# Gram matmuls merged into one block late in each tile, gather pacing cut back, and the last even tile written out by hand on TensorE and ScalarE

A Trainium2 kernel in raw Bass, reviewed for correctness before it was run.

## The reference

~~~python
import numpy as np
import jax
import jax.numpy as jnp
def _softmax(x, axis=-1):
    return jax.nn.softmax(x, axis=axis)
def _gelu(x):
    return jax.nn.gelu(x, approximate=True)
def _silu(x):
    return jax.nn.silu(x)
def _sigmoid(x):
    return jax.nn.sigmoid(x)
def _layernorm(x, axis=-1, eps=1e-05):
    m = jnp.mean(x, axis=axis, keepdims=True)
    v = jnp.var(x, axis=axis, keepdims=True)
    return (x - m) / jnp.sqrt(v + eps)
def _scatter_add(tgt, idx, src, axis=0):
    return tgt.at[idx].add(src)
def _segment_sum(src, seg, n):
    return jax.ops.segment_sum(src, seg, n)
kernel_name = 'mk_dlrm_tower_d1_rec_r8_55f27a'
def setup_inputs(seed: int=0):
    np.random.seed(seed)
    _w = jnp.asarray
    def _rec_inputs():
        import jax
        import jax.numpy as jnp
        _tk = jax.random.key(seed)
        ids = jnp.stack([jax.random.randint(jax.random.fold_in(_tk, 200 + f), (2048,), 0, v, jnp.int32) for f, v in enumerate([1000, 1000, 12500, 1000, 1250, 125000, 1250, 12500, 1000, 1250, 12500, 1000, 12500, 1000, 1250, 1000, 1250, 12500, 1000, 12500, 1000, 1250, 12500, 1250, 1000, 1000])], axis=1)
        tbl_0 = 0.05 * jax.random.normal(jax.random.fold_in(_tk, 500 + 0), (1000, 128), jnp.float32)
        tbl_1 = 0.05 * jax.random.normal(jax.random.fold_in(_tk, 500 + 1), (1000, 128), jnp.float32)
        tbl_2 = 0.05 * jax.random.normal(jax.random.fold_in(_tk, 500 + 2), (12500, 128), jnp.float32)
        tbl_3 = 0.05 * jax.random.normal(jax.random.fold_in(_tk, 500 + 3), (1000, 128), jnp.float32)
        tbl_4 = 0.05 * jax.random.normal(jax.random.fold_in(_tk, 500 + 4), (1250, 128), jnp.float32)
        tbl_5 = 0.05 * jax.random.normal(jax.random.fold_in(_tk, 500 + 5), (125000, 128), jnp.float32)
        tbl_6 = 0.05 * jax.random.normal(jax.random.fold_in(_tk, 500 + 6), (1250, 128), jnp.float32)
        tbl_7 = 0.05 * jax.random.normal(jax.random.fold_in(_tk, 500 + 7), (12500, 128), jnp.float32)
        tbl_8 = 0.05 * jax.random.normal(jax.random.fold_in(_tk, 500 + 8), (1000, 128), jnp.float32)
        tbl_9 = 0.05 * jax.random.normal(jax.random.fold_in(_tk, 500 + 9), (1250, 128), jnp.float32)
        tbl_10 = 0.05 * jax.random.normal(jax.random.fold_in(_tk, 500 + 10), (12500, 128), jnp.float32)
        tbl_11 = 0.05 * jax.random.normal(jax.random.fold_in(_tk, 500 + 11), (1000, 128), jnp.float32)
        tbl_12 = 0.05 * jax.random.normal(jax.random.fold_in(_tk, 500 + 12), (12500, 128), jnp.float32)
        tbl_13 = 0.05 * jax.random.normal(jax.random.fold_in(_tk, 500 + 13), (1000, 128), jnp.float32)
        tbl_14 = 0.05 * jax.random.normal(jax.random.fold_in(_tk, 500 + 14), (1250, 128), jnp.float32)
        tbl_15 = 0.05 * jax.random.normal(jax.random.fold_in(_tk, 500 + 15), (1000, 128), jnp.float32)
        tbl_16 = 0.05 * jax.random.normal(jax.random.fold_in(_tk, 500 + 16), (1250, 128), jnp.float32)
        tbl_17 = 0.05 * jax.random.normal(jax.random.fold_in(_tk, 500 + 17), (12500, 128), jnp.float32)
        tbl_18 = 0.05 * jax.random.normal(jax.random.fold_in(_tk, 500 + 18), (1000, 128), jnp.float32)
        tbl_19 = 0.05 * jax.random.normal(jax.random.fold_in(_tk, 500 + 19), (12500, 128), jnp.float32)
        tbl_20 = 0.05 * jax.random.normal(jax.random.fold_in(_tk, 500 + 20), (1000, 128), jnp.float32)
        tbl_21 = 0.05 * jax.random.normal(jax.random.fold_in(_tk, 500 + 21), (1250, 128), jnp.float32)
        tbl_22 = 0.05 * jax.random.normal(jax.random.fold_in(_tk, 500 + 22), (12500, 128), jnp.float32)
        tbl_23 = 0.05 * jax.random.normal(jax.random.fold_in(_tk, 500 + 23), (1250, 128), jnp.float32)
        tbl_24 = 0.05 * jax.random.normal(jax.random.fold_in(_tk, 500 + 24), (1000, 128), jnp.float32)
        tbl_25 = 0.05 * jax.random.normal(jax.random.fold_in(_tk, 500 + 25), (1000, 128), jnp.float32)
        _rk = jax.random.fold_in(_tk, 7)
        r_dense_proj = -0.000520686 + 1.00062 * jax.random.normal(jax.random.fold_in(_rk, 101), (2048, 128), jnp.float32)
        W_top1 = 0.0405887 * jax.random.normal(jax.random.fold_in(_tk, 801), (607, 512), jnp.float32)
        W_top2 = 0.0441942 * jax.random.normal(jax.random.fold_in(_tk, 802), (512, 256), jnp.float32)
        W_top3 = 0.0625 * jax.random.normal(jax.random.fold_in(_tk, 803), (256, 1), jnp.float32)
        b_top1 = jnp.zeros((512,), jnp.float32)
        b_top2 = jnp.zeros((256,), jnp.float32)
        return (r_dense_proj, ids, tbl_0, tbl_1, tbl_2, tbl_3, tbl_4, tbl_5, tbl_6, tbl_7, tbl_8, tbl_9, tbl_10, tbl_11, tbl_12, tbl_13, tbl_14, tbl_15, tbl_16, tbl_17, tbl_18, tbl_19, tbl_20, tbl_21, tbl_22, tbl_23, tbl_24, tbl_25, W_top1, b_top1, W_top2, b_top2, W_top3)
    r_dense_proj, ids, tbl_0, tbl_1, tbl_2, tbl_3, tbl_4, tbl_5, tbl_6, tbl_7, tbl_8, tbl_9, tbl_10, tbl_11, tbl_12, tbl_13, tbl_14, tbl_15, tbl_16, tbl_17, tbl_18, tbl_19, tbl_20, tbl_21, tbl_22, tbl_23, tbl_24, tbl_25, W_top1, b_top1, W_top2, b_top2, W_top3 = _rec_inputs()
    def _L0_rec_setup():
        import jax, jax.numpy as jnp
        import numpy as np
        key = jax.random.key(seed)
        k1, k2 = jax.random.split(key)
        B, N_SPARSE, D = (2048, 26, 128)
        dense_proj = jax.random.normal(k1, (B, D), dtype=jnp.float32)
        sparse_embs = jax.random.normal(k2, (B, N_SPARSE, D), dtype=jnp.float32)
        return {'dense_proj': dense_proj, 'sparse_embs': sparse_embs}
    _L0_rec_all = _L0_rec_setup()
    _L0_rec_in = {k: v for k, v in _L0_rec_all.items() if k in ()}
    del _L0_rec_all
    return {'r_dense_proj': r_dense_proj, 'ids': ids, 'tbl_0': tbl_0, 'tbl_1': tbl_1, 'tbl_2': tbl_2, 'tbl_3': tbl_3, 'tbl_4': tbl_4, 'tbl_5': tbl_5, 'tbl_6': tbl_6, 'tbl_7': tbl_7, 'tbl_8': tbl_8, 'tbl_9': tbl_9, 'tbl_10': tbl_10, 'tbl_11': tbl_11, 'tbl_12': tbl_12, 'tbl_13': tbl_13, 'tbl_14': tbl_14, 'tbl_15': tbl_15, 'tbl_16': tbl_16, 'tbl_17': tbl_17, 'tbl_18': tbl_18, 'tbl_19': tbl_19, 'tbl_20': tbl_20, 'tbl_21': tbl_21, 'tbl_22': tbl_22, 'tbl_23': tbl_23, 'tbl_24': tbl_24, 'tbl_25': tbl_25, 'W_top1': W_top1, 'b_top1': b_top1, 'W_top2': W_top2, 'b_top2': b_top2, 'W_top3': W_top3}
def reference(r_dense_proj, ids, tbl_0, tbl_1, tbl_2, tbl_3, tbl_4, tbl_5, tbl_6, tbl_7, tbl_8, tbl_9, tbl_10, tbl_11, tbl_12, tbl_13, tbl_14, tbl_15, tbl_16, tbl_17, tbl_18, tbl_19, tbl_20, tbl_21, tbl_22, tbl_23, tbl_24, tbl_25, W_top1, b_top1, W_top2, b_top2, W_top3):
    import jax
    import jax.numpy as jnp
    def _L0_rec_ref(dense_proj, sparse_embs):
        import jax, jax.numpy as jnp
        import numpy as np
        all_vecs = jnp.concatenate([dense_proj[:, None, :], sparse_embs], axis=1)
        n = all_vecs.shape[1]
        interactions = jnp.einsum('bnd,bmd->bnm', all_vecs, all_vecs)
        rows, cols = np.triu_indices(n, k=1)
        interact_flat = interactions[:, rows, cols]
        return jnp.concatenate([dense_proj, interact_flat], axis=1)
    e = jnp.stack([tbl_0[ids[:, 0]], tbl_1[ids[:, 1]], tbl_2[ids[:, 2]], tbl_3[ids[:, 3]], tbl_4[ids[:, 4]], tbl_5[ids[:, 5]], tbl_6[ids[:, 6]], tbl_7[ids[:, 7]], tbl_8[ids[:, 8]], tbl_9[ids[:, 9]], tbl_10[ids[:, 10]], tbl_11[ids[:, 11]], tbl_12[ids[:, 12]], tbl_13[ids[:, 13]], tbl_14[ids[:, 14]], tbl_15[ids[:, 15]], tbl_16[ids[:, 16]], tbl_17[ids[:, 17]], tbl_18[ids[:, 18]], tbl_19[ids[:, 19]], tbl_20[ids[:, 20]], tbl_21[ids[:, 21]], tbl_22[ids[:, 22]], tbl_23[ids[:, 23]], tbl_24[ids[:, 24]], tbl_25[ids[:, 25]]], axis=1)
    z = _L0_rec_ref(r_dense_proj, e)
    z = z.reshape(z.shape[0], -1)
    h = jnp.concatenate([z, r_dense_proj], axis=1)
    h = jnp.maximum(h @ W_top1 + b_top1, 0.0)
    h = jnp.maximum(h @ W_top2 + b_top2, 0.0)
    y = h @ W_top3
    return y
_drawn_inputs = setup_inputs
def setup_inputs(seed=0):
    import zlib
    import numpy as np
    out = dict(_drawn_inputs(seed))
    spreads = {'b_top1': (0.0, 0.1), 'b_top2': (0.0, 0.1)}
    factors = {}
    for name, (base, spread) in spreads.items():
        noise = np.random.default_rng([zlib.crc32(name.encode()), seed]).standard_normal(out[name].shape)
        drawn = base * np.exp(spread * noise) if base else spread * noise
        out[name] = jnp.asarray(drawn.astype(out[name].dtype))
    for name, factor in factors.items():
        out[name] = (out[name] * factor).astype(out[name].dtype)
    return out
~~~

## The kernel before

This version passed the check below.

~~~python
from contextlib import ExitStack
import numpy as np
import concourse.bass as bass
from concourse import mybir
F32 = mybir.dt.float32
F32R = mybir.dt.float32r
I32 = mybir.dt.int32
ACT = mybir.ActivationFunctionType
ALU = mybir.AluOpType
P = 128
D = 128
TABLES = 26
VECS = TABLES + 1
LOOKUPS = 10
LOOK_ROWS = 1000
LOOK_K = 125
LOOK_CH = LOOK_ROWS // LOOK_K
UNIT_CH = LOOK_CH // 2
LOAD_K = LOOK_K // 16 * 16
RAWS = 4
SLOTS = 5
HALF_UNITS = LOOKUPS // 2
GATHERS = TABLES - LOOKUPS
ROWS = GATHERS
ROW = 28
HALF = ROW // 2
FOLD = HALF - 1
QUAD = 32
PAIRS = VECS * (VECS - 1) // 2
CHUNKS = 3
CHUNK = PAIRS // CHUNKS
GROUP = 4
GROUPS = GATHERS // GROUP
HALF_GATHERS = GATHERS // 2
HALF_GROUPS = HALF_GATHERS // GROUP
DUOS = LOOKUPS // 2
DUO_BANK = (2, 0, 1, 0, 1)
DUO_BACK = (5, 3, 3, 2, 2)
EARLY = 4
PARTS = 4
GRAM_PARTS = tuple(QUAD * n // PARTS for n in range(PARTS + 1))
H1, H2 = 512, 256
Y_PARTS = P // QUAD
def pair_rows(fields):
    vector = [0] + [1 + f for f in fields]
    rows = []
    for i in range(FOLD):
        for p in range(VECS):
            a, b = (p, i + HALF) if p < i + HALF else (i, p - FOLD)
            a, b = sorted((vector[a], vector[b]))
            rows.append(a * VECS - a * (a + 1) // 2 + b - a - 1)
    return np.array(rows)
def build(nc, dense_rows, ids, look_ids, tables, look_tables, w1_dense, w1_pairs, b1, w2, b2, w3,
          fold_mask, identity, row_numbers, out):
    batch = dense_rows.shape[1]
    tiles = batch // P
    pairs = tiles // 2
    assert tiles % 2 == 0 and pairs >= 3 and len(tables) == GATHERS and GROUPS == 4
    PAIR = 2 * P
    with ExitStack() as ctx:
        def sb(name, shape, dt=F32):
            return ctx.enter_context(nc.sbuf_tensor(name, shape, dt))
        def psum(name, shape):
            return ctx.enter_context(nc.psum_tensor(name, shape, F32))
        def sem(name):
            return ctx.enter_context(nc.semaphore(name))
        ids_sb = sb("ids_sb", [P, tiles, GATHERS], I32)
        vecs = [sb(f"vecs{j}", [P, ROWS, D]) for j in range(2)]
        vecs_both = sb("vecs_T", [D, 2, P, ROW])
        vecs_T = [vecs_both[:, j, :, :] for j in range(2)]
        raw = [sb(f"raw{k}", [P, LOOK_CH * D]) for k in range(RAWS)]
        look_hi = sb("look_hi", [LOOK_K, LOOKUPS, LOOK_CH, D], F32R)
        look_lo = sb("look_lo", [LOOK_K, LOOKUPS, LOOK_CH, D], F32R)
        assert LOOKUPS % 2 == 0 and LOOKUPS % SLOTS == 0
        STEP_IDS = LOOKUPS // 2
        step_ids = [sb(f"step_ids{a}", [P, STEP_IDS, PAIR], I32) for a in range(2)]
        onehot = sb("onehot", [LOOK_K, SLOTS, UNIT_CH, PAIR], F32R)
        looked = sb("looked", [D, LOOKUPS, PAIR])
        row_no = sb("row_no", [P, LOOK_CH])
        gram_rows = sb("gram_rows", [P, 2, FOLD, QUAD])
        pair_rows_sb = sb("pair_rows_sb", [P, PAIRS])
        block_ip = pair_rows_sb[:, :].rearrange("p (i m) -> p i m", i=FOLD)
        dense_new = sb("dense_new", [D, PAIR])
        dense_T = sb("dense_T", [D, PAIR])
        pairs_T = sb("pairs_T", [P, CHUNKS, PAIR])
        h1_T = raw[3][:, 0:H1 // P * PAIR].rearrange("p (c b) -> p c b", c=H1 // P)
        h2_T = raw[0][:, 0:H2 // P * PAIR].rearrange("p (c b) -> p c b", c=H2 // P)
        y_rows = raw[1][:, 0:PAIR // Y_PARTS]
        w1_sb = sb("w1_sb", [P, 1 + CHUNKS, H1])
        w2_sb = sb("w2_sb", [P, H1 // P, H2])
        b2_sb = sb("b2_sb", [P, H2 // P])
        w3_sb = sb("w3_sb", [P, H2 // P, QUAD])
        ident = sb("ident", [P, P])
        mask = sb("mask", [P, FOLD, FOLD], I32)
        look_odd = psum("look_odd", [D, 512])
        vec_act = [psum(f"vec_act{j}", [P, GROUP, P]) for j in range(2)]
        gram = psum("gram", [P, QUAD, QUAD])
        small = psum("small", [P, 512])
        hid1 = psum("hid1", [P, 2, PAIR])
        look_bank = psum("look_ps", [D, 512])
        hid1_bank = hid1[:, :, :].rearrange("p o b -> p (o b)")
        look_ps = [look_bank[:, :], look_odd[:, :], hid1_bank]
        pairs_ps = small[:, 0:CHUNKS * P].rearrange("p (c b) -> p c b", c=CHUNKS)
        hid2 = hid1
        y_ps = small[:, 0:PAIR // Y_PARTS]
        pairs_end = look_bank[:, 0:CHUNKS * P].rearrange("p (c b) -> p c b", c=CHUNKS)
        gram_banks = gram[:, :, :].rearrange("p g n -> p (g n)")
        vec_banks = [bank[:, :, :].rearrange("p v b -> p (v b)") for bank in vec_act]
        hid1_end = [look_bank[:, 0:PAIR], gram_banks[:, 0:PAIR], gram_banks[:, 512:512 + PAIR], vec_banks[0][:, 0:PAIR]]
        hid2_end = [small[:, 0:PAIR], vec_banks[1][:, 0:PAIR]]
        y_ends = [hid1[:, 0, 0:PAIR // Y_PARTS], look_odd[:, 0:PAIR // Y_PARTS]]
        def raw_table(f):
            return raw[f % RAWS][0:LOOK_K, :].rearrange("p (c d) -> p c d", c=LOOK_CH)
        w1_dense_raw = raw[LOOKUPS % RAWS][:, 0:2 * H1].rearrange("p (c n) -> p c n", c=2)
        ids_in = sem("ids_in")
        dense_new_in, dense_in = sem("dense_new_in"), sem("dense_in")
        gathered = [[sem(f"gathered{j}_{h}") for h in range(2)] for j in range(2)]
        first_ids_in = sem("first_ids_in")
        step_ids_in = [sem(f"step_ids_in{a}") for a in range(2)]
        table_in = [sem(f"table_in{n}") for n in range(LOOKUPS)]
        table_high, table_split = sem("table_high"), sem("table_split")
        w1_dense_in = sem("w1_dense_in")
        onehot_made, onehot_used, looked_up = sem("onehot_made"), sem("onehot_used"), sem("looked_up")
        early_merged, late_merged = sem("early_merged"), sem("late_merged")
        gather_begun, fold_begun = sem("gather_begun"), sem("fold_begun")
        gram_half0, gram_half1 = sem("gram_half0"), sem("gram_half1")
        ident_in, weights_in, mask_in, row_no_in = sem("ident_in"), sem("weights_in"), sem("mask_in"), sem("row_no_in")
        dve_set, w1d_summed = sem("dve_set"), sem("w1d_summed")
        turned, copied = sem("turned"), sem("copied")
        dense_placed = sem("dense_placed")
        gram_ready, gram_turned = sem("gram_ready"), sem("gram_turned")
        half_turned, half_copied, folded = sem("half_turned"), sem("half_copied"), sem("folded")
        pairs_ready, pairs_copied = sem("pairs_ready"), sem("pairs_copied")
        h1_ready, h1_copied = sem("h1_ready"), sem("h1_copied")
        h2_ready, h2_copied = sem("h2_ready"), sem("h2_copied")
        y_ready, y_copied, y_out = sem("y_ready"), sem("y_copied"), sem("y_out")
        def at(n):
            return bass.ds(n * P, P)
        def positive(n):
            return not isinstance(n, int) or n > 0
        FIRST_TURN, SECOND_TURN = 4, 4
        def q_bank(j, q):
            return q % 2
        def units(a):
            return [(i, (a * LOOKUPS + i) // 2, (a * LOOKUPS + i) % 2) for i in range(LOOKUPS)]
        with nc.Block() as block:
            @block.sync
            def _(sp):
                def load_dense_new(pair):
                    if positive(pair):
                        sp.wait_ge(dense_placed, 2 * pair)
                    sp.dma_start(dense_new[:, :], dense_rows[:, bass.ds(pair * PAIR, PAIR)]).then_inc(dense_new_in, 16)
                def load_dense(pair):
                    if positive(pair):
                        sp.wait_ge(h1_ready, 2 * pair)
                    sp.dma_start(dense_T[:, :], dense_rows[:, bass.ds(pair * PAIR, PAIR)]).then_inc(dense_in, 16)
                def load_step(s, a, pair, tables=slice(0, STEP_IDS), loaded=None):
                    if positive(s - 1):
                        sp.wait_ge(onehot_made, LOOKUPS * (s - 1))
                    count = (tables.stop - tables.start) * PAIR
                    src = look_ids[a, bass.ds(pair * STEP_IDS * PAIR + tables.start * PAIR, count)]
                    sp.dma_start(step_ids[a][:, tables, :].rearrange("p f b -> p (f b)"),
                                 src.unsqueeze(0).broadcast_to([P, count])).then_inc(loaded or step_ids_in[a], 16)
                def load_table(f):
                    if f >= RAWS:
                        sp.wait_ge(table_split, f - RAWS + 1)
                    src = look_tables[f].rearrange("(p c) d -> p c d", c=LOOK_CH)
                    for rows in (slice(0, LOAD_K), slice(LOAD_K, LOOK_K)):
                        sp.dma_start(raw_table(f)[rows], src[rows]).then_inc(table_in[f], 16)
                def load_weight(dst, src):
                    sp.dma_start(dst, src).then_inc(weights_in, 16)
                sp.dma_start(ids_sb[:, :, :], ids).then_inc(ids_in, 16)
                sp.dma_start(row_no[:, :], row_numbers).then_inc(row_no_in, 16)
                load_step(0, 0, 0, slice(0, 1), first_ids_in)
                load_table(0)
                load_step(0, 0, 0, slice(1, STEP_IDS))
                load_table(1)
                sp.dma_start(ident[:, :], identity).then_inc(ident_in, 16)
                load_dense_new(0)
                load_table(2)
                load_step(1, 1, 0)
                load_table(3)
                for f in range(4, LOOKUPS):
                    load_table(f)
                load_dense(0)
                load_step(2, 0, 1)
                sp.dma_start(mask[:, :, :].rearrange("p i q -> p (i q)"), fold_mask).then_inc(mask_in, 16)
                load_weight(b2_sb[:, :], b2)
                load_weight(w3_sb[:, :, :].rearrange("p c n -> p (c n)"), w3)
                load_weight(w1_sb[0:CHUNK, 1:3, :], w1_pairs[0:2 * CHUNK, :].rearrange("(c k) n -> k c n", k=CHUNK))
                load_weight(w1_sb[0:CHUNK, 3, :], w1_pairs[2 * CHUNK:3 * CHUNK, :])
                load_weight(w1_sb[CHUNK:CHUNK + 1, 3, :], b1)
                load_weight(w2_sb[:, :, :], w2.rearrange("(c k) n -> k c n", k=P))
                sp.wait_ge(table_split, LOOKUPS - RAWS + 1)
                sp.dma_start(w1_dense_raw, w1_dense.rearrange("(c k) n -> k c n", k=D)).then_inc(w1_dense_in, 16)
                load_step(3, 1, 1)
                load_dense_new(1)
                with sp.Fori(2, pairs) as r:
                    load_step(2 * r, 0, r)
                    load_step(2 * r + 1, 1, r)
                    load_dense(r - 1)
                    load_dense_new(r)
                load_dense(pairs - 1)
                sp.wait_ge(y_out, 16 * (pairs + 1))
            @block.gpsimd
            def _(pool):
                def gather(t):
                    j = t % 2
                    if t >= 2:
                        pool.wait_ge(turned, GROUPS * (t - 1))
                        if t >= 3:
                            pool.wait_ge(gram_half1, t - 2)
                        pool.sem_inc(gather_begun, 1)
                    for k in range(GATHERS):
                        if k % HALF_GATHERS == 0 and t < 2 and t + k > 0:
                            pool.wait_ge(onehot_used, SLOTS * (2 * t + k // HALF_GATHERS))
                            pool.sem_inc(gather_begun, 1)
                        if k == HALF_GATHERS and t >= 2:
                            pool.wait_ge(gram_half0, t - 1)
                            pool.sem_inc(gather_begun, 1)
                        nc.gpsimd.indirect_dma_start(
                            out=vecs[j][:, k, :], out_offset=None, in_=tables[k],
                            in_offset=bass.IndirectOffsetOnAxis(ap=ids_sb[:, t, k:k + 1], axis=0),
                        ).then_inc(gathered[j][k // HALF_GATHERS], 16)
                pool.wait_ge(ids_in, 16)
                for t in range(tiles):
                    gather(t)
            @block.tensor
            def _(pe):
                def turn_group(t, j, q):
                    n = GROUPS * t + q
                    if positive(n - 1):
                        pe.wait_ge(copied, n - 1)
                    for v in range(GROUP):
                        last = nc.tensor.transpose(vec_act[q_bank(j, q)][:, v, :], vecs[j][:, q * GROUP + v, :],
                                                   ident[:, :])
                    last.then_inc(turned, 1)
                def rows_in(j, pair, half):
                    pe.wait_ge(gathered[j][half], 16 * HALF_GATHERS * (pair + 1))
                def turn_half(t, j, pair, half):
                    rows_in(j, pair, half)
                    for q in range(HALF_GROUPS) if half == 0 else range(HALF_GROUPS, GROUPS):
                        turn_group(t, j, q)
                def look_up(s, a, pair, i):
                    _, f, half = units(a)[i]
                    duo = f // 2
                    bank = look_ps[DUO_BANK[duo]][:, f % 2 * PAIR:(f % 2 + 1) * PAIR]
                    if isinstance(pair, int) and pair == 0 and half == 0:
                        pe.wait_ge(table_split, f + 1)
                    pe.wait_ge(onehot_made, LOOKUPS * s + i + 1)
                    if half == 0 and f % 2 == 0 and positive(DUOS * pair + duo + 1 - DUO_BACK[duo]):
                        pe.wait_ge(looked_up, DUOS * pair + duo + 1 - DUO_BACK[duo])
                    if half == 0 and f == 0 and positive(pair - 2):
                        pe.wait_ge(h2_copied, pair - 1)
                    for c in range(UNIT_CH):
                        ch = half * UNIT_CH + c
                        nc.tensor.matmul(bank, look_hi[:, f, ch, :], onehot[:, i % SLOTS, c, :],
                                         start=ch == 0, stop=False)
                        last = nc.tensor.matmul(bank, look_lo[:, f, ch, :], onehot[:, i % SLOTS, c, :],
                                                start=False, stop=ch == LOOK_CH - 1)
                    last.then_inc(onehot_used, 1)
                def pairs_out(t, j, pair, bank=pairs_ps):
                    pe.wait_ge(folded, t + 1)
                    if positive(t):
                        pe.wait_ge(pairs_copied, t)
                    if j == 0 and positive(pair - 1):
                        pe.wait_ge(y_copied, pair)
                    for c in range(CHUNKS):
                        last = nc.tensor.transpose(
                            bank[0:CHUNK, c, :],
                            pair_rows_sb[:, c * CHUNK:(c + 1) * CHUNK], ident[:, :])
                    last.then_inc(pairs_ready, 1)
                def layer1_operands(o):
                    cols = slice(o * P, (o + 1) * P)
                    operands = [(w1_sb[:, 0, cols], dense_T[:, :])]
                    for c in range(CHUNKS):
                        k = CHUNK + (c == CHUNKS - 1)
                        operands.append((w1_sb[0:k, 1 + c, cols], pairs_T[0:k, c, :]))
                    return operands
                def layer2_operand(o, c):
                    return w2_sb[:, c, o * P:(o + 1) * P], h1_T[:, c, :]
                def layer1(m, half, look=True):
                    if half == 0:
                        pe.wait_ge(pairs_copied, 2 * m + 2)
                        pe.wait_ge(dense_in, 16 * (m + 1))
                        if positive(m):
                            pe.wait_ge(h2_copied, m + 1)
                        if look:
                            pe.wait_ge(looked_up, DUOS * (m + 2) + 1)
                    if half == 1:
                        pe.wait_ge(h1_copied, 2 * m + 1)
                    for o in range(2):
                        for c, operand in enumerate(layer1_operands(2 * half + o)):
                            last = nc.tensor.matmul(hid1[:, o, :], *operand, start=c == 0, stop=c == CHUNKS)
                    last.then_inc(h1_ready, 1)
                def layer2(m):
                    pe.wait_ge(h1_copied, 2 * m + 2)
                    for o in range(H2 // P):
                        for c in range(H1 // P):
                            last = nc.tensor.matmul(hid2[:, o, :], *layer2_operand(o, c),
                                                    start=c == 0, stop=c == H1 // P - 1)
                    last.then_inc(h2_ready, 1)
                def layer3_parts(bank):
                    for c in range(H2 // P):
                        for g in range(Y_PARTS):
                            last = nc.tensor.matmul(bank[g * QUAD:(g + 1) * QUAD, :], w3_sb[:, c, :],
                                                    h2_T[:, c, g * PAIR // Y_PARTS:(g + 1) * PAIR // Y_PARTS],
                                                    start=c == 0, stop=c == H2 // P - 1)
                    return last
                def layer3(m, bank=y_ps):
                    pe.wait_ge(h2_copied, m + 2)
                    if bank is y_ps:
                        pe.wait_ge(pairs_copied, 2 * m + 3)
                    layer3_parts(bank).then_inc(y_ready, 1)
                def gram_part(j, part):
                    for g in range(GRAM_PARTS[part], GRAM_PARTS[part + 1]):
                        for s in range(P // QUAD):
                            v = vecs_T[j][:, s * QUAD + g, :]
                            last = nc.tensor.matmul(
                                gram[s * QUAD:s * QUAD + VECS, g, 0:2 * FOLD], v[:, 0:VECS],
                                v.rearrange("d (h n) -> d h n", h=2)[:, :, 0:FOLD], start=True, stop=True)
                    return last
                def wait_for_vecs(t, j, pair):
                    pe.wait_ge(copied, GROUPS * (t + 1))
                    pe.wait_ge(dense_placed, t + 1)
                    if j == 0:
                        pe.wait_ge(looked_up, DUOS * (pair + 1))
                        if positive(pair):
                            pe.wait_ge(early_merged, pair)
                    elif positive(pair):
                        pe.wait_ge(late_merged, 2 * pair)
                    if positive(t):
                        pe.wait_ge(gram_turned, t)
                def gram_first(t, j, pair):
                    wait_for_vecs(t, j, pair)
                    gram_part(j, 0).then_inc(gram_half0, 1)
                    gram_part(j, 1)
                def gram_second(j):
                    gram_part(j, 2).then_inc(gram_half1, 1)
                    gram_part(j, 3).then_inc(gram_ready, 1)
                def tile(t, j, pair, first=False, mlp=True, look=True):
                    n, k, ahead = t + 1, 1 - j, pair + j
                    def unit(i):
                        if look:
                            look_up(t + 2, j, pair + 1, i)
                    if mlp and j == 1:
                        layer1(pair - 1, 1)
                    rows_in(k, ahead, 0)
                    unit(0)
                    turn_group(n, k, 0)
                    unit(1)
                    turn_group(n, k, 1)
                    if not first:
                        pairs_out(t - 1, j, pair)
                    unit(2)
                    unit(3)
                    unit(4)
                    gram_first(t, j, pair)
                    if mlp and j == 1:
                        layer2(pair - 1)
                    unit(5)
                    rows_in(k, ahead, 1)
                    turn_group(n, k, 2)
                    unit(6)
                    turn_group(n, k, 3)
                    unit(7)
                    if mlp and j == 0:
                        layer1(pair - 1, 0, look)
                    unit(8)
                    unit(9)
                    gram_second(j)
                    if mlp and j == 1:
                        layer3(pair - 1)
                pe.wait_ge(ident_in, 16)
                pe.wait_ge(dve_set, 3)
                for i in range(LOOKUPS):
                    if i == FIRST_TURN:
                        turn_half(0, 0, 0, 0)
                    look_up(0, 0, 0, i)
                for i in range(LOOKUPS):
                    if i == SECOND_TURN:
                        turn_half(0, 0, 0, 1)
                    look_up(1, 1, 0, i)
                tile(0, 0, 0, first=True, mlp=False)
                tile(1, 1, 0, mlp=False)
                pe.wait_ge(w1d_summed, 1)
                pe.wait_ge(weights_in, 6 * 16)
                with pe.Fori(1, pairs - 1) as r:
                    tile(2 * r, 0, r)
                    tile(2 * r + 1, 1, r)
                last = tiles - 1
                tile(last - 1, 0, pairs - 1, look=False)
                layer1(pairs - 2, 1)
                gram_first(last, 1, pairs - 1)
                gram_second(1)
                pairs_out(last - 1, 1, pairs - 1, bank=pairs_end)
                layer2(pairs - 2)
                pairs_out(last, 1, pairs)
                pe.wait_ge(dense_in, 16 * pairs)
                pe.wait_ge(gram_turned, tiles)
                pe.wait_ge(pairs_copied, last)
                end_ops = [layer1_operands(o) for o in range(H1 // P)]
                for o in range(H1 // P):
                    nc.tensor.matmul(hid1_end[o], *end_ops[o][0], start=True, stop=False)
                layer3(pairs - 2, y_ends[0])
                pe.wait_ge(pairs_copied, tiles)
                for o in range(H1 // P):
                    for c in range(1, 1 + CHUNKS):
                        end = nc.tensor.matmul(hid1_end[o], *end_ops[o][c], start=False, stop=c == CHUNKS)
                    end.then_inc(h1_ready, 1)
                pe.wait_ge(y_copied, pairs)
                for c, o in ((0, 0), (0, 1), (1, 0), (1, 1), (2, 0), (3, 0), (2, 1), (3, 1)):
                    if o == 0:
                        pe.wait_ge(h1_copied, 2 * (pairs - 1) + c + 1)
                    end = nc.tensor.matmul(hid2_end[o], *layer2_operand(o, c), start=c == 0, stop=c == H1 // P - 1)
                    if c == H1 // P - 1:
                        end.then_inc(h2_ready, 1)
                pe.wait_ge(h2_copied, pairs + 2)
                layer3_parts(y_ends[1]).then_inc(y_ready, 1)
            def copy_group(engine_copy, bank, j, q):
                lo = 1 + q * GROUP
                return engine_copy(vecs_T[j][:, :, lo:lo + GROUP], bank[:, :, :].rearrange("d v b -> d b v"))
            @block.vector
            def _(dve):
                def turn(t):
                    dve.wait_ge(gram_ready, t + 1)
                    nc.vector.transpose(gram_rows[:, :, :, :].rearrange("p h n m -> p (h n m)"),
                                        gram[:, :, 0:2 * FOLD].rearrange("p g n -> p n g")).then_inc(gram_turned, 1)
                    dve.wait_ge(gram_turned, t + 1)
                    if positive(t):
                        dve.wait_ge(pairs_ready, t)
                    nc.vector.tensor_copy(block_ip, gram_rows[:, 1, :, 0:VECS]).then_inc(half_copied, 1)
                    dve.wait_ge(half_copied, t + 1)
                    dve.sem_inc(fold_begun, 1)
                    nc.vector.copy_predicated(block_ip[:, :, HALF:VECS], mask[:, :, :],
                                              gram_rows[:, 0, :, 1:HALF]).then_inc(folded, 1)
                def make_unit(s, a, i, f, half):
                    if positive(LOOKUPS * s + i + 1 - SLOTS):
                        dve.wait_ge(onehot_used, LOOKUPS * s + i + 1 - SLOTS)
                    for c in range(UNIT_CH):
                        ch = half * UNIT_CH + c
                        last = nc.vector.tensor_scalar(
                            onehot[:, i % SLOTS, c, :], step_ids[a][0:LOOK_K, f - a * LOOKUPS // 2, :],
                            row_no[0:LOOK_K, ch:ch + 1], None, ALU.is_equal)
                    last.then_inc(onehot_made, 1)
                def take_low(f):
                    dve.wait_ge(table_high, f + 1)
                    nc.vector.tensor_tensor(look_lo[:, f, :, :], raw_table(f), look_hi[:, f, :, :].bitcast(F32),
                                            ALU.subtract).then_inc(table_split, 1)
                def tile(t, j, pair, first=False, look=True):
                    made = units(j)
                    def unit(i):
                        if look:
                            make_unit(t + 2, j, *made[i])
                    if look:
                        dve.wait_ge(step_ids_in[j], 16 * (pair + 2))
                    for i in range(HALF_UNITS):
                        unit(i)
                    if not first:
                        turn(t - 1)
                    for i in range(HALF_UNITS, LOOKUPS):
                        unit(i)
                nc.vector.memset(gram[:, 0:16, :], 0.0).then_inc(dve_set, 1)
                nc.vector.memset(gram[:, 16:32, :], 0.0).then_inc(dve_set, 1)
                nc.vector.memset(pairs_T[96:P, CHUNKS - 1, :], 1.0).then_inc(dve_set, 1)
                dve.wait_ge(row_no_in, 16)
                dve.wait_ge(first_ids_in, 16)
                for s in range(2):
                    for i, f, half in units(s):
                        if i == 2 * (1 - s):
                            dve.wait_ge(step_ids_in[s], 16)
                        make_unit(s, s, i, f, half)
                        if half == 1:
                            take_low(f)
                tile(0, 0, 0, first=True)
                dve.wait_ge(mask_in, 16)
                tile(1, 1, 0)
                dve.wait_ge(w1_dense_in, 16)
                nc.vector.tensor_tensor(w1_sb[:, 0, :], w1_dense_raw[:, 0, :], w1_dense_raw[:, 1, :],
                                        ALU.add).then_inc(w1d_summed, 1)
                with dve.Fori(1, pairs - 1) as r:
                    tile(2 * r, 0, r)
                    tile(2 * r + 1, 1, r)
                last = tiles - 1
                turn(last - 2)
                turn(last - 1)
                def turn_half(h):
                    return nc.vector.transpose(gram_rows[:, h, :, :].rearrange("p n m -> p (n m)"),
                                               gram[:, :, h * FOLD:(h + 1) * FOLD].rearrange("p g n -> p n g"))
                dve.wait_ge(gram_ready, tiles)
                dve.wait_ge(folded, last)
                turn_half(1).then_inc(half_turned, 1)
                turn_half(0).then_inc(gram_turned, 1)
                dve.wait_ge(gram_turned, tiles)
                dve.wait_ge(half_copied, tiles)
                dve.sem_inc(fold_begun, 1)
                nc.vector.copy_predicated(block_ip[:, :, HALF:VECS], mask[:, :, :],
                                          gram_rows[:, 0, :, 1:HALF]).then_inc(folded, 1)
            @block.scalar
            def _(act):
                def copy(t, j, q):
                    act.wait_ge(turned, GROUPS * t + q + 1)
                    copy_group(nc.scalar.copy, vec_act[q_bank(j, q)], j, q).then_inc(copied, 1)
                def place_dense(t, j, pair):
                    act.wait_ge(dense_new_in, 16 * (pair + 1))
                    nc.scalar.copy(vecs_T[j][:, :, 0], dense_new[:, j * P:(j + 1) * P]).then_inc(dense_placed, 1)
                def copy_pairs(t, j, bank=pairs_ps):
                    act.wait_ge(pairs_ready, t + 1)
                    nc.scalar.copy(pairs_T[0:CHUNK, :, j * P:(j + 1) * P], bank[0:CHUNK, :, :]).then_inc(pairs_copied, 1)
                def relu1(m, half):
                    act.wait_ge(h1_ready, 2 * m + half + 1)
                    nc.scalar.activation(h1_T[:, 2 * half:2 * half + 2, :], hid1[:, :, :], ACT.Relu).then_inc(h1_copied, 1)
                def relu2(m):
                    act.wait_ge(h2_ready, m + 1)
                    nc.scalar.activation(h2_T[:, 0, :], hid2[:, 0, :], ACT.Relu, bias=b2_sb[:, 0:1])
                    nc.scalar.activation(h2_T[:, 1, :], hid2[:, 1, :], ACT.Relu,
                                         bias=b2_sb[:, 1:2]).then_inc(h2_copied, 1)
                def result(m, bank=y_ps):
                    act.wait_ge(y_ready, m + 1)
                    act.wait_ge(y_out, 16 * (m + 1))
                    nc.scalar.copy(y_rows, bank).then_inc(y_copied, 1)
                    act.wait_ge(y_copied, m + 2)
                    act.dma_start(out[bass.ds(m * Y_PARTS, Y_PARTS), :], y_rows[0:P:QUAD, :]).then_inc(y_out, 16)
                def take_looked(s, a, pair, i):
                    _, f, half = units(a)[i]
                    if half == 0 or f % 2 == 0:
                        return
                    duo, lo = f // 2, f - 1
                    bank = look_ps[DUO_BANK[duo]]
                    tables = bank.rearrange("d (v j b) -> d v j b", v=2, j=2)
                    act.wait_ge(onehot_used, LOOKUPS * s + i + 1)
                    if isinstance(pair, int) and pair == 0:
                        nc.scalar.copy(vecs_both[:, :, :, 1 + ROWS + lo:1 + ROWS + f + 1].rearrange("d j b v -> d v j b"),
                                       tables).then_inc(looked_up, 1)
                    elif f < EARLY:
                        if f == 1 and positive(pair - 1):
                            act.wait_ge(early_merged, pair - 1)
                            act.wait_ge(late_merged, 2 * pair - 3)
                        nc.scalar.copy(looked[:, lo:f + 1, :].rearrange("d v b -> d (v b)"), bank).then_inc(looked_up, 1)
                    else:
                        if f == EARLY + 1 and positive(pair - 1):
                            act.wait_ge(late_merged, 2 * (pair - 1))
                        nc.scalar.copy(vecs_T[0][:, :, 1 + ROWS + lo:1 + ROWS + f + 1].rearrange("d b v -> d v b"),
                                       tables[:, :, 0, :])
                        nc.scalar.copy(looked[:, lo:f + 1, P:PAIR], tables[:, :, 1, :]).then_inc(looked_up, 1)
                def merge(j, pair, early):
                    fs = slice(0, EARLY) if early else slice(EARLY, LOOKUPS)
                    act.wait_ge(looked_up, DUOS * pair + fs.stop // 2)
                    done = early_merged if j == 0 else late_merged
                    nc.scalar.copy(vecs_T[j][:, :, 1 + ROWS + fs.start:1 + ROWS + fs.stop].rearrange("d b v -> d v b"),
                                   looked[:, fs, j * P:(j + 1) * P]).then_inc(done, 1)
                def tile(t, j, pair, first=False, mlp=True, look=True):
                    n, k = t + 1, 1 - j
                    def unit(i):
                        if look:
                            take_looked(t + 2, j, pair + 1, i)
                    if mlp and j == 1:
                        relu1(pair - 1, 1)
                    copy(n, k, 0)
                    copy(n, k, 1)
                    if not first:
                        copy_pairs(t - 1, 1 - j)
                    place_dense(n, k, pair + j)
                    if j == 0 and not first:
                        merge(1, pair, True)
                    if j == 1:
                        merge(0, pair + 1, True)
                    unit(1)
                    unit(3)
                    copy(n, k, 2)
                    unit(5)
                    copy(n, k, 3)
                    if j == 0 and not first:
                        merge(1, pair, False)
                    unit(7)
                    if mlp and j == 0:
                        relu1(pair - 1, 0)
                    if mlp and j == 1:
                        relu2(pair - 1)
                    unit(9)
                    if mlp and j == 1:
                        result(pair - 1)
                def take_high(f):
                    act.wait_ge(table_in[f], 2 * 16)
                    nc.scalar.copy(look_hi[:, f, :, :], raw_table(f)).then_inc(table_high, 1)
                act.sem_inc(y_out, 16)
                act.sem_inc(h2_copied, 1)
                act.sem_inc(y_copied, 1)
                ahead = LOOKUPS // 2
                for k in range(ahead):
                    take_high(k)
                for s in range(2):
                    for i, f, half in units(s):
                        if s == 0 and i == FIRST_TURN:
                            for q in range(HALF_GROUPS):
                                copy(0, 0, q)
                            place_dense(0, 0, 0)
                        if s == 1 and i == SECOND_TURN:
                            for q in range(HALF_GROUPS, GROUPS):
                                copy(0, 0, q)
                        take_looked(s, s, 0, i)
                        if half == 1 and f + ahead < LOOKUPS:
                            take_high(f + ahead)
                tile(0, 0, 0, first=True, mlp=False)
                act.wait_ge(dve_set, 3)
                act.wait_ge(weights_in, 6 * 16)
                tile(1, 1, 0, mlp=False)
                with act.Fori(1, pairs - 1) as r:
                    tile(2 * r, 0, r)
                    tile(2 * r + 1, 1, r)
                last = tiles - 1
                tile(last - 1, 0, pairs - 1, look=False)
                relu1(pairs - 2, 1)
                copy_pairs(last - 1, 0, pairs_end)
                act.wait_ge(half_turned, 1)
                act.wait_ge(pairs_ready, last)
                nc.scalar.copy(block_ip, gram_rows[:, 1, :, 0:VECS]).then_inc(half_copied, 1)
                relu2(pairs - 2)
                copy_pairs(last, 1)
                result(pairs - 2, y_ends[0])
                for o in range(H1 // P):
                    act.wait_ge(h1_ready, 2 * (pairs - 1) + o + 1)
                    nc.scalar.activation(h1_T[:, o, :], hid1_end[o], ACT.Relu).then_inc(h1_copied, 1)
                for o in range(H2 // P):
                    act.wait_ge(h2_ready, pairs - 1 + o + 1)
                    nc.scalar.activation(h2_T[:, o, :], hid2_end[o], ACT.Relu, bias=b2_sb[:, o:o + 1]).then_inc(h2_copied, 1)
                result(pairs - 1, y_ends[1])
def kernel(**inputs):
    import concourse.bacc as bacc
    from concourse.bass_utils import run_bass_kernel_spmd
    nc = bacc.Bacc("TRN2", target_bir_lowering=False, num_devices=1)
    w1 = np.asarray(inputs["W_top1"])
    dense = np.ascontiguousarray(np.asarray(inputs["r_dense_proj"]).T)
    ids = np.asarray(inputs["ids"])
    small = [f for f in range(TABLES) if inputs[f"tbl_{f}"].shape[0] == LOOK_ROWS][:LOOKUPS]
    large = [f for f in range(TABLES) if f not in small]
    arrays = {
        "dense": dense,
        "ids": np.ascontiguousarray(ids[:, large].reshape(-1, P, GATHERS).transpose(1, 0, 2)),
        "look_ids": np.ascontiguousarray(ids[:, small].T.reshape(2, LOOKUPS // 2, -1, 2 * P).transpose(0, 2, 1, 3)
                                         .reshape(2, -1)),
        "w1_dense": np.ascontiguousarray(np.concatenate([w1[0:D], w1[D + PAIRS:]], axis=0)),
        "w1_pairs": np.ascontiguousarray(w1[D:D + PAIRS][pair_rows(large + small)]),
        "b1": np.ascontiguousarray(np.asarray(inputs["b_top1"]).reshape(1, H1)),
        "w2": np.ascontiguousarray(inputs["W_top2"]),
        "b2": np.ascontiguousarray(np.asarray(inputs["b_top2"]).reshape(H2 // P, P).T),
        "w3": np.ascontiguousarray(np.pad(np.asarray(inputs["W_top3"]).reshape(H2 // P, P).T[:, :, None],
                                          ((0, 0), (0, 0), (0, QUAD - 1))).reshape(P, -1)),
        "fold_mask": np.ascontiguousarray(np.broadcast_to(
            np.triu(np.ones((FOLD, FOLD), np.int32)).reshape(1, -1), (P, FOLD * FOLD))),
        "identity": np.eye(P, dtype=np.float32),
        "row_numbers": np.arange(P * LOOK_CH, dtype=np.float32).reshape(P, LOOK_CH),
    }
    for f in range(TABLES):
        arrays[f"tbl_{f}"] = np.ascontiguousarray(inputs[f"tbl_{f}"])
    ap = {name: nc.dram_tensor(name, a.shape, mybir.dt.from_np(a.dtype), kind="ExternalInput").ap()
          for name, a in arrays.items()}
    out = nc.dram_tensor("y", (dense.shape[1] * Y_PARTS // (2 * P), 2 * P // Y_PARTS), F32, kind="ExternalOutput").ap()
    build(nc, ap["dense"], ap["ids"], ap["look_ids"], [ap[f"tbl_{f}"] for f in large],
          [ap[f"tbl_{f}"] for f in small], ap["w1_dense"], ap["w1_pairs"], ap["b1"], ap["w2"], ap["b2"],
          ap["w3"], ap["fold_mask"], ap["identity"], ap["row_numbers"], out)
    r = run_bass_kernel_spmd(nc, [arrays], core_ids=[0])
    return np.ascontiguousarray(r.results[0]["y"]).reshape(dense.shape[1], 1)
~~~

## The change

The change issues the interaction (Gram) matmuls of a tile as one run, `gram_all`, after unit 8, instead of two halves spread over the tile. It puts `layer3` and unit 9 behind them. The gathers keep only the waits at the start of each tile, so `gram_half0` goes away. The tail's look-free tile becomes an explicit sequence that starts the Gram and the pending layer 1 before it turns the last tile's rows.

~~~diff
--- before.py
+++ after.py
@@ -25,8 +25,9 @@
 ROW = 28
 HALF = ROW // 2
 FOLD = HALF - 1
 QUAD = 32
+Y_PARTS = P // QUAD
 PAIRS = VECS * (VECS - 1) // 2
 CHUNKS = 3
 CHUNK = PAIRS // CHUNKS
 GROUP = 4
@@ -39,9 +40,8 @@
 EARLY = 4
 PARTS = 4
 GRAM_PARTS = tuple(QUAD * n // PARTS for n in range(PARTS + 1))
 H1, H2 = 512, 256
-Y_PARTS = P // QUAD
 def pair_rows(fields):
     vector = [0] + [1 + f for f in fields]
     rows = []
     for i in range(FOLD):
@@ -122,9 +122,9 @@
         w1_dense_in = sem("w1_dense_in")
         onehot_made, onehot_used, looked_up = sem("onehot_made"), sem("onehot_used"), sem("looked_up")
         early_merged, late_merged = sem("early_merged"), sem("late_merged")
         gather_begun, fold_begun = sem("gather_begun"), sem("fold_begun")
-        gram_half0, gram_half1 = sem("gram_half0"), sem("gram_half1")
+        gram_half1 = sem("gram_half1")
         ident_in, weights_in, mask_in, row_no_in = sem("ident_in"), sem("weights_in"), sem("mask_in"), sem("row_no_in")
         dve_set, w1d_summed = sem("dve_set"), sem("w1d_summed")
         turned, copied = sem("turned"), sem("copied")
         dense_placed = sem("dense_placed")
@@ -211,14 +211,8 @@
                         if t >= 3:
                             pool.wait_ge(gram_half1, t - 2)
                         pool.sem_inc(gather_begun, 1)
                     for k in range(GATHERS):
-                        if k % HALF_GATHERS == 0 and t < 2 and t + k > 0:
-                            pool.wait_ge(onehot_used, SLOTS * (2 * t + k // HALF_GATHERS))
-                            pool.sem_inc(gather_begun, 1)
-                        if k == HALF_GATHERS and t >= 2:
-                            pool.wait_ge(gram_half0, t - 1)
-                            pool.sem_inc(gather_begun, 1)
                         nc.gpsimd.indirect_dma_start(
                             out=vecs[j][:, k, :], out_offset=None, in_=tables[k],
                             in_offset=bass.IndirectOffsetOnAxis(ap=ids_sb[:, t, k:k + 1], axis=0),
                         ).then_inc(gathered[j][k // HALF_GATHERS], 16)
@@ -330,13 +324,12 @@
                     elif positive(pair):
                         pe.wait_ge(late_merged, 2 * pair)
                     if positive(t):
                         pe.wait_ge(gram_turned, t)
-                def gram_first(t, j, pair):
+                def gram_all(t, j, pair):
                     wait_for_vecs(t, j, pair)
-                    gram_part(j, 0).then_inc(gram_half0, 1)
+                    gram_part(j, 0)
                     gram_part(j, 1)
-                def gram_second(j):
                     gram_part(j, 2).then_inc(gram_half1, 1)
                     gram_part(j, 3).then_inc(gram_ready, 1)
                 def tile(t, j, pair, first=False, mlp=True, look=True):
                     n, k, ahead = t + 1, 1 - j, pair + j
@@ -354,9 +347,8 @@
                         pairs_out(t - 1, j, pair)
                     unit(2)
                     unit(3)
                     unit(4)
-                    gram_first(t, j, pair)
                     if mlp and j == 1:
                         layer2(pair - 1)
                     unit(5)
                     rows_in(k, ahead, 1)
@@ -364,18 +356,18 @@
                     unit(6)
                     turn_group(n, k, 3)
                     unit(7)
                     if mlp and j == 0:
-                        layer1(pair - 1, 0, look)
+                        layer1(pair - 1, 0)
                     unit(8)
-                    unit(9)
-                    gram_second(j)
+                    gram_all(t, j, pair)
                     if mlp and j == 1:
                         layer3(pair - 1)
-                pe.wait_ge(ident_in, 16)
+                    unit(9)
                 pe.wait_ge(dve_set, 3)
                 for i in range(LOOKUPS):
                     if i == FIRST_TURN:
+                        pe.wait_ge(ident_in, 16)
                         turn_half(0, 0, 0, 0)
                     look_up(0, 0, 0, i)
                 for i in range(LOOKUPS):
                     if i == SECOND_TURN:
@@ -388,12 +380,15 @@
                 with pe.Fori(1, pairs - 1) as r:
                     tile(2 * r, 0, r)
                     tile(2 * r + 1, 1, r)
                 last = tiles - 1
-                tile(last - 1, 0, pairs - 1, look=False)
+                gram_all(last - 1, 0, pairs - 1)
+                pairs_out(last - 2, 0, pairs - 1)
+                layer1(pairs - 2, 0, look=False)
+                turn_half(last, 1, pairs - 1, 0)
+                turn_half(last, 1, pairs - 1, 1)
                 layer1(pairs - 2, 1)
-                gram_first(last, 1, pairs - 1)
-                gram_second(1)
+                gram_all(last, 1, pairs - 1)
                 pairs_out(last - 1, 1, pairs - 1, bank=pairs_end)
                 layer2(pairs - 2)
                 pairs_out(last, 1, pairs)
                 pe.wait_ge(dense_in, 16 * pairs)
@@ -608,9 +603,15 @@
                 with act.Fori(1, pairs - 1) as r:
                     tile(2 * r, 0, r)
                     tile(2 * r + 1, 1, r)
                 last = tiles - 1
-                tile(last - 1, 0, pairs - 1, look=False)
+                copy_pairs(last - 2, 1)
+                merge(1, pairs - 1, True)
+                merge(1, pairs - 1, False)
+                place_dense(last, 1, pairs - 1)
+                relu1(pairs - 2, 0)
+                for q in range(GROUPS):
+                    copy(last, 1, q)
                 relu1(pairs - 2, 1)
                 copy_pairs(last - 1, 0, pairs_end)
                 act.wait_ge(half_turned, 1)
                 act.wait_ge(pairs_ready, last)
~~~

## The check

The check is the build for the chip, then a run in the instruction-level simulator with its race detector on. The run must end, and the outputs must be finite and agree with the reference within bounds. The ways it can end:

A. it passes
B. a data race: two accesses to the same memory (SBUF, PSUM or DRAM) that nothing orders, a PSUM bank conflict among them
C. a semaphore race: a wait that different increments can meet, or an increment or clear that is not ordered with a wait and can change what the wait sees
D. deadlock or hang: instructions wait on each other for ever, whether the build finds the cycle, the simulator stops, or the run times out
E. NaN or inf turns up in an output or on the way
F. wrong values: finite, but they differ from the reference by more than the check allows
G. a read of memory that was never written or still holds another tile's data, or an access out of bounds
H. the build refuses the kernel: no space, an operand or instruction that the hardware rules do not allow, or a check of the builder such as low-precision accumulation
I. the chip stops the program with an error

## The review, before the run

With 2048 rows, tiles = 16, pairs = 8 and last = 15. The TensorE, VectorE and ScalarE loops run r = 1..6.

**Gather buffers `vecs[j]`.** This is the first suspicion, because two wait statements were removed.
- For t >= 2, `pool.wait_ge(turned, GROUPS * (t - 1))` stays ahead of all 16 gathers. It covers all four groups of tile t-2, the previous reader of `vecs[j]`, so both halves are protected.
- `gram_half0` and the t < 2 `onehot_used` waits guarded no bytes of `vecs`: the Gram reads `vecs_T`, and at t < 2 the buffers are fresh.
- `gathered[j][half]` gains 8*16 = 128 per tile, and `rows_in` waits for 128*(pair+1). The next gather into that buffer starts only after `turned`, so increments of two tiles cannot mix.
- No use of `gram_half0` remains.

**`gram_all` in the loop.**
- `copied`, `dense_placed`, `looked_up`, `early_merged` and `late_merged` at the values waited for are all produced in ScalarE's earlier tiles.
- `gram_turned >= t` comes from VectorE's `turn(t-1)` in the middle of its tile t. The units before it need `onehot_used` up to tile t-1's unit 9.
- That unit 9 now follows `gram_all(t-1)`, which needs `turn(t-2)` from the VectorE tile before. There is no cycle.

**`layer3` ahead of unit 9.**
- It needs `h2_copied >= m+2`. ScalarE runs `relu2` before its `unit(9)`, so that wait does not depend on the later unit.
- `result` comes after `unit(9)` and waits on `y_ready`, which is already issued.
- `small` is shared with the pairs. `pairs_copied >= 2m+3` guards `layer3`, and `y_copied >= pair` guards the next `pairs_out`.

**PSUM accumulation across the inserted work.** Units 8 and 9 are the two halves of one group in `look_odd`. `gram_all` writes `gram` and `layer3` writes `small`, so no other start flag touches that bank. The old code already split units 4 and 5 in the same way.

**`vecs_T` reuse.** Writes for tile t+1 follow `turned` or `pairs_ready` from TensorE's tile t, and `gram_all(t-1)` precedes both. `take_looked` into `vecs_T[0]` waits for unit 1 of the odd tile, also after the even Gram.

**Identity.** The `ident_in` wait moves to i == 4, directly before the first transpose. Lookups do not read `ident`.

**Tail, the least trusted place.** TensorE:
- `gram_all(14)` needs copied 60, dense_placed 15, looked_up 40, early_merged 7 and gram_turned 14. The first four exist after the loop, and `turn(13)` gives the last.
- `pairs_out(13)` needs folded 14, pairs_copied 13 and y_copied 7. `result(5)` brings `y_copied` to 7.
- `layer1(6, 0, look=False)` needs pairs_copied 14, dense_in 7*16 and h2_copied 7. The hid1 bank's last lookup was drained long before.
- `turn_half(15)` needs gather 15, whose waits are turned 56 and gram_half1 13.
- `layer1(6, 1)` needs h1_copied 13.
- `gram_all(15)` needs copied 64, dense_placed 16, late_merged 14 and gram_turned 15.

ScalarE:
- It runs `copy_pairs(13)`, both merges, `place_dense(15)`, `relu1(6,0)`, four copies, then `relu1(6,1)`. Where these wait for TensorE, it is in the order in which TensorE signals them.
- The merges and the dense column now precede the copies into `vecs_T[1]`. `copy_pairs(13)` waits `pairs_ready >= 14`, which follows `gram_all(13)`, so there is no overwrite race.
- Every call of the removed `tile(last - 1, ...)` is present once, so the counts still match.

VectorE's tail is unchanged. `turn(14)` waits gram_ready 15 and pairs_ready 14, and both precede `gram_all(15)`'s wait.

**End banks.** `vec_banks[0]`, `gram_banks` and `look_bank` are reused for the last layer 1 only after copied 64, gram_turned 16 and pairs_copied 15.

**SyncE.** The `h1_ready` and `dense_placed` waits see the same totals: `load_dense(7)` waits 14 and `load_dense_new(7)` waits 14.

**Build and numerics.** Operands, shapes and dtypes are unchanged, and `Y_PARTS` is still defined after `P` and `QUAD`. Up to 32 gathers may now queue at the start, about 128 rows each, which looks like a matter of time only.

A 89%, B 3%, C 1%, D 4%, E 0.5%, F 1%, G 0.5%, H 0.5%, I 0.5%.

Forecast: A.

## The result

The version failed with a data race.

~~~text
RaceCondition: Single-core race (core 0)
WRITE(gram_rows) without proper synchronization with prior op READ(gram_rows) which is DVE instruction #696, but this WRITE is only synchronized with DVE instructions through #695.
Prior Instruction I-3134 : DVE CopyPredicated out=[dt.float32@pair_rows_sb_set+14:[[351, 128], [27, 13], [1, 13]]] in=[dt.int32@mask_set:[[169, 128], [1, 169]], dt.float32@gram_rows_set+1:[[832, 128], [32, 13], [1, 13]]]  update:S[folded]++1
Current Instruction I-3136 : DVE StreamTranspose wait:S[gram_ready]>=15 out=[dt.float32@gram_rows_set:[[832, 128], [1, 832]]] in=[dt.float32@gram_set:[[1024, 128], [1, 26], [32, 32]]]  update:S[gram_turned]++1
~~~

## The repair

A later version passed the same check. Against the failing version:

~~~diff
--- before.py
+++ after.py
@@ -478,6 +478,7 @@
                     tile(2 * r + 1, 1, r)
                 last = tiles - 1
                 turn(last - 2)
+                dve.wait_ge(folded, last - 1)
                 turn(last - 1)
                 def turn_half(h):
                     return nc.vector.transpose(gram_rows[:, h, :, :].rearrange("p n m -> p (n m)"),
~~~

## Why

The fault is a write-after-read on `gram_rows` in VectorE's tail, caused by a new order of calls on TensorE.

Each `turn(t)` on VectorE uses `gram_rows` in three steps. The transpose writes it after `dve.wait_ge(gram_ready, t + 1)`. A `tensor_copy` reads its second half. Then `copy_predicated` reads its first half and raises `folded` to t+1. Inside `turn`, nothing waits for `folded`. The next turn's transpose writes all of `gram_rows` again, and its only wait is on `gram_ready`.

The passing version ordered these two through TensorE. In every call of `tile` after the first, `pairs_out(t - 1, j, pair)` came before `gram_first` and `gram_second`. `pairs_out(t - 1)` begins with `pe.wait_ge(folded, t + 1)` for its own tile number, which is `folded >= t` here. TensorE runs in order, so the `gram_ready` increment of tile t could not happen until `folded` had reached t. When VectorE saw `gram_ready >= t + 1`, it had also been told that the `copy_predicated` of `turn(t-1)` was complete.

The loop keeps this order after the change: `gram_all(t, j, pair)` still follows `pairs_out` in `tile`. The hand-written tail reverses it:

`gram_all(last - 1, 0, pairs - 1)`
`pairs_out(last - 2, 0, pairs - 1)`

With last = 15, `gram_all(14)` raises `gram_ready` to 15 before TensorE reaches `pairs_out(13)`, where it waits for `folded >= 14`. On its way, `gram_all(14)` waits for `gram_turned >= 14`. That only shows that the transpose of `turn(13)` is done, not its `copy_predicated`.

So `turn(14)` can pass `gram_ready >= 15` while nothing has reported the `copy_predicated` of `turn(13)` complete. That pair is the one in the tool message: a CopyPredicated that updates `S[folded]++1`, and a StreamTranspose with `wait:S[gram_ready]>=15` that writes `gram_rows_set`.

The wait for `pairs_ready` in `turn` comes too late to help. For t = 14 it does imply `folded >= 14`, through `pairs_out(13)`. But it stands after the transpose and protects only `block_ip`.

The repair adds `dve.wait_ge(folded, last - 1)` between `turn(last - 2)` and `turn(last - 1)`. `turn(13)` raises `folded` to 14, and the wait asks for 14, so the transpose of `turn(14)` starts only after that read has completed. The wait is for the exact increment of the conflicting instruction, so this is a real ordering and not a way of hiding the report. It cannot deadlock, because the increment comes from an instruction VectorE has already issued.

The turns on either side need nothing. `turn(13)` is ordered by the last loop tile, where `pairs_out(12)` precedes `gram_all(13)`. The final turn already has `dve.wait_ge(folded, last)`, since `gram_all(15)` also runs before `pairs_out(14)`.

The repair is this one line, and the repaired version passed. The removed gather waits, the removal of `gram_half0`, the moved `ident_in` wait, the later `layer3` and `unit(9)`, and ScalarE's tail therefore needed no repair under this check. Calling `pairs_out(13)` before `gram_all(14)` in the tail should restore the old chain as well; this is not run.

The tool's "only synchronized with DVE instructions through #695" fits VectorE's own wait on `half_copied`, but the message does not say which instruction #695 is.

## On a chip

The evidence does not show harm on a chip. The page "VectorE: DVE Perf Modes" of the Trainium skill says that the next op does not start until the pipeline has emptied, but also that an op that is not held starts earlier, and that this gap is no data-visibility fence. By its model the transpose here is not held, since the operands all start at partition 0. Its measured stale cases are reads after writes, and nothing shown measures a write after a read on one engine, so a wrong fold is neither shown nor excluded.

## The review in hindsight

The review missed the fault and gave B 3%. The step that went wrong is "VectorE's tail is unchanged. `turn(14)` waits gram_ready 15 and pairs_ready 14, and both precede `gram_all(15)`'s wait." It checks that the waits will be met. It does not ask what meeting `gram_ready >= 15` still proves about earlier VectorE work. Unchanged waiting code was taken as safe although the place of the increment had moved.

`gram_rows` is not listed among the buffers, so the conflicting read and write were never paired. The review did have the needed facts: it lists `gram_all(14)` first and then "`pairs_out(13)` needs folded 14". Reading those in order shows that `gram_ready` 15 no longer follows `folded` 14.

The code also held a direct hint. The final turn carries `dve.wait_ge(folded, last)`, in the one place where the old TensorE tail ran the Gram before the previous tile's `pairs_out`. The change created that same order one tile earlier and added no such wait.

## What to carry to other kernels

When calls on one engine are reordered, list for each semaphore increment that moved which waits used to stand before it. Other engines may have relied on those waits without naming them. Then recheck unchanged code that waits on that semaphore, including two instructions of the same engine that share a buffer, because the checker did not take program order on VectorE as ordering. A wait that appears in only one copy of a repeated sequence often marks the order that needs it.
